# Pacing of the per-tile row gathers on the Pool queue in the edge phase

A Trainium2 kernel in raw Bass, reviewed for correctness before it was run.

## The reference

~~~python
import numpy as np
import jax
import jax.numpy as jnp
def _softmax(x, axis=-1):
    return jax.nn.softmax(x, axis=axis)
def _gelu(x):
    return jax.nn.gelu(x, approximate=True)
def _silu(x):
    return jax.nn.silu(x)
def _sigmoid(x):
    return jax.nn.sigmoid(x)
def _layernorm(x, axis=-1, eps=1e-05):
    m = jnp.mean(x, axis=axis, keepdims=True)
    v = jnp.var(x, axis=axis, keepdims=True)
    return (x - m) / jnp.sqrt(v + eps)
def _scatter_add(tgt, idx, src, axis=0):
    return tgt.at[idx].add(src)
def _segment_sum(src, seg, n):
    return jax.ops.segment_sum(src, seg, n)
kernel_name = 'mk_metaformer_d2_conv_nhwc256_r4_540b03'
def setup_inputs(seed: int=0):
    np.random.seed(seed)
    _w = jnp.asarray
    def _rec_inputs():
        import jax
        import jax.numpy as jnp
        _gk = jax.random.key(seed)
        x = -0.000125 + 0.9999 * jax.random.normal(jax.random.fold_in(_gk, 1), (8, 32, 32, 64), jnp.float32)
        return x
    x = _rec_inputs()
    def _L0_conv_setup():
        import jax, jax.numpy as jnp
        import numpy as np
        B, H, W, C = (8, 32, 32, 64)
        key = jax.random.key(seed)
        k1, k2 = jax.random.split(key)
        x = jax.random.normal(k1, (B, H, W, C), dtype=jnp.float32)
        gamma = jax.random.normal(k2, (), dtype=jnp.float32)
        return {'x': x, 'gamma': gamma}
    _L0_conv_all = _L0_conv_setup()
    _L0_conv_in = {k: v for k, v in _L0_conv_all.items() if k in ('gamma',)}
    del _L0_conv_all
    def _L0_ffn_setup():
        import jax, jax.numpy as jnp
        import numpy as np
        D_MODEL = 64
        N_EXPERTS = 16
        HIDDEN = 128
        SCALE = 0.02
        key = jax.random.key(seed)
        ks = jax.random.split(key, 5)
        x = jax.random.normal(ks[0], (4, 2048, D_MODEL), dtype=jnp.float32)
        gate_w = jax.random.normal(ks[1], (D_MODEL, N_EXPERTS), dtype=jnp.float32) * SCALE
        gate_b = jnp.zeros((N_EXPERTS,), dtype=jnp.float32)
        w1 = jax.random.normal(ks[2], (N_EXPERTS, D_MODEL, HIDDEN), dtype=jnp.float32) * SCALE
        w2 = jax.random.normal(ks[3], (N_EXPERTS, D_MODEL, HIDDEN), dtype=jnp.float32) * SCALE
        w3 = jax.random.normal(ks[4], (N_EXPERTS, HIDDEN, D_MODEL), dtype=jnp.float32) * SCALE
        return {'x': x, 'gate_w': gate_w, 'gate_b': gate_b, 'w1': w1, 'w2': w2, 'w3': w3}
    _L0_ffn_all = _L0_ffn_setup()
    _L0_ffn_in = {k: v for k, v in _L0_ffn_all.items() if k in ('gate_w', 'gate_b', 'w1', 'w2', 'w3')}
    del _L0_ffn_all
    def _L1_conv_setup():
        import jax, jax.numpy as jnp
        import numpy as np
        H_CONST = 1.0
        def binarize(w, H=H_CONST):
            return jnp.where(w >= 0, H, -H).astype(w.dtype)
        key = jax.random.key(seed)
        k1, k2 = jax.random.split(key)
        x = jax.random.normal(k1, (32, 56, 56, 64), dtype=jnp.float32)
        kernel = jax.random.normal(k2, (3, 3, 64, 64), dtype=jnp.float32) * 0.05
        return {'x': x, 'kernel': kernel}
    _L1_conv_all = _L1_conv_setup()
    _L1_conv_in = {k: v for k, v in _L1_conv_all.items() if k in ('kernel',)}
    del _L1_conv_all
    def _L1_ffn_setup():
        import jax, jax.numpy as jnp
        import numpy as np
        B, N, D = (16, 1024, 64)
        NUM_EXPERTS, TOP_K, HEADS = (4, 2, 4)
        N_EDGES = 262144
        LN_EPS = 1e-05
        def _layernorm(x, g, b):
            mu = x.mean(-1, keepdims=True)
            var = ((x - mu) ** 2).mean(-1, keepdims=True)
            return (x - mu) * jax.lax.rsqrt(var + LN_EPS) * g + b
        def _forward(x, edge_index, W_gat, att_src, att_dst, b_gat, ln_gamma, ln_beta, W1, b1, W2, b2):
            Bc, Nc, Dc = x.shape
            M = Bc * Nc
            x_flat = x.reshape(M, Dc)
            h = (x_flat @ W_gat).reshape(M, HEADS, NUM_EXPERTS)
            loops = jnp.arange(M, dtype=edge_index.dtype)
            src = jnp.concatenate([edge_index[0], loops])
            dst = jnp.concatenate([edge_index[1], loops])
            a_src = (h * att_src).sum(-1)
            a_dst = (h * att_dst).sum(-1)
            e = jax.nn.leaky_relu(a_src[src] + a_dst[dst], negative_slope=0.2)
            e_max = jax.ops.segment_max(e, dst, num_segments=M)
            ee = jnp.exp(e - e_max[dst])
            denom = jax.ops.segment_sum(ee, dst, num_segments=M)
            alpha = ee / (denom[dst] + 1e-16)
            msg = h[src] * alpha[:, :, None]
            agg = jax.ops.segment_sum(msg, dst, num_segments=M).reshape(M, HEADS * NUM_EXPERTS) + b_gat
            scores = _layernorm(agg, ln_gamma, ln_beta).reshape(M, HEADS, NUM_EXPERTS).mean(1)
            scores = scores.reshape(Bc, Nc, NUM_EXPERTS)
            topk_s, topk_i = jax.lax.top_k(scores, TOP_K)
            w = jax.nn.softmax(topk_s, axis=-1)
            out = jnp.zeros_like(x)
            for ei in range(NUM_EXPERTS):
                g = jnp.where(topk_i == ei, w, 0.0).sum(-1)
                hh = jax.nn.gelu(x @ W1[ei] + b1[ei], approximate=False)
                out = out + g[..., None] * (hh @ W2[ei] + b2[ei])
            return out
        key = jax.random.key(seed)
        ks = jax.random.split(key, 8)
        s = 0.05
        return {'x': jax.random.normal(ks[0], (B, N, D), jnp.float32), 'W_gat': jax.random.normal(ks[1], (D, HEADS * NUM_EXPERTS), jnp.float32) * s, 'att_src': jax.random.normal(ks[2], (HEADS, NUM_EXPERTS), jnp.float32) * s, 'att_dst': jax.random.normal(ks[3], (HEADS, NUM_EXPERTS), jnp.float32) * s, 'b_gat': jnp.zeros((HEADS * NUM_EXPERTS,), jnp.float32), 'ln_gamma': jnp.ones((HEADS * NUM_EXPERTS,), jnp.float32), 'ln_beta': jnp.zeros((HEADS * NUM_EXPERTS,), jnp.float32), 'W1': jax.random.normal(ks[4], (NUM_EXPERTS, D, 2 * D), jnp.float32) * s, 'b1': jnp.zeros((NUM_EXPERTS, 2 * D), jnp.float32), 'W2': jax.random.normal(ks[5], (NUM_EXPERTS, 2 * D, D), jnp.float32) * s, 'b2': jnp.zeros((NUM_EXPERTS, D), jnp.float32), 'edge_index': jax.random.randint(ks[6], (2, N_EDGES), 0, B * N, jnp.int32)}
    _L1_ffn_all = _L1_ffn_setup()
    _L1_ffn_in = {k: v for k, v in _L1_ffn_all.items() if k in ('W_gat', 'att_src', 'att_dst', 'b_gat', 'ln_gamma', 'ln_beta', 'W1', 'b1', 'W2', 'b2', 'edge_index')}
    del _L1_ffn_all
    return {'x': x, 'L0_conv_gamma': _L0_conv_in['gamma'], 'L0_ffn_gate_w': _L0_ffn_in['gate_w'], 'L0_ffn_gate_b': _L0_ffn_in['gate_b'], 'L0_ffn_w1': _L0_ffn_in['w1'], 'L0_ffn_w2': _L0_ffn_in['w2'], 'L0_ffn_w3': _L0_ffn_in['w3'], 'L1_conv_kernel': _L1_conv_in['kernel'], 'L1_ffn_W_gat': _L1_ffn_in['W_gat'], 'L1_ffn_att_src': _L1_ffn_in['att_src'], 'L1_ffn_att_dst': _L1_ffn_in['att_dst'], 'L1_ffn_b_gat': _L1_ffn_in['b_gat'], 'L1_ffn_ln_gamma': _L1_ffn_in['ln_gamma'], 'L1_ffn_ln_beta': _L1_ffn_in['ln_beta'], 'L1_ffn_W1': _L1_ffn_in['W1'], 'L1_ffn_b1': _L1_ffn_in['b1'], 'L1_ffn_W2': _L1_ffn_in['W2'], 'L1_ffn_b2': _L1_ffn_in['b2'], 'L1_ffn_edge_index': _L1_ffn_in['edge_index']}
def reference(x, L0_conv_gamma, L0_ffn_gate_w, L0_ffn_gate_b, L0_ffn_w1, L0_ffn_w2, L0_ffn_w3, L1_conv_kernel, L1_ffn_W_gat, L1_ffn_att_src, L1_ffn_att_dst, L1_ffn_b_gat, L1_ffn_ln_gamma, L1_ffn_ln_beta, L1_ffn_W1, L1_ffn_b1, L1_ffn_W2, L1_ffn_b2, L1_ffn_edge_index):
    import jax
    import jax.numpy as jnp
    def _L0_conv_ref(x, gamma):
        import jax, jax.numpy as jnp
        import numpy as np
        B, H, W, C = (8, 32, 32, 64)
        xp = jnp.transpose(x, (0, 3, 2, 1))
        b, c, w, h = xp.shape
        p = xp.reshape(b, c, w * h)
        q = jnp.swapaxes(p, 1, 2)
        s = jnp.einsum('bcn,bnd->bcd', p, q)
        m = jax.nn.softmax(s, axis=-1)
        n = jnp.einsum('bnc,bcd->bnd', q, m)
        n_new = jnp.swapaxes(n, 1, 2).reshape(b, c, w, h)
        out = gamma * n_new + xp
        return jnp.transpose(out, (0, 3, 2, 1))
    def _L0_ffn_ref(x, gate_w, gate_b, w1, w2, w3):
        import jax, jax.numpy as jnp
        import numpy as np
        D_MODEL = 64
        N_EXPERTS = 16
        HIDDEN = 128
        SCALE = 0.02
        n_experts = w1.shape[0]
        logits = jnp.einsum('bsd,de->bse', x, gate_w) + gate_b
        probs = jax.nn.softmax(logits, axis=-1)
        top_probs, top_idx = jax.lax.top_k(probs, 2)
        top_probs = top_probs / jnp.sum(top_probs, axis=-1, keepdims=True)
        dispatch = jnp.sum(jax.nn.one_hot(top_idx, n_experts, dtype=x.dtype) * top_probs[..., None], axis=-2)
        h1 = jnp.einsum('bsd,edh->bseh', x, w1)
        h2 = jnp.einsum('bsd,edh->bseh', x, w2)
        hidden = jax.nn.silu(h1) * h2
        expert_out = jnp.einsum('bseh,eho->bseo', hidden, w3)
        return jnp.einsum('bseo,bse->bso', expert_out, dispatch)
    def _L1_conv_ref(x, kernel):
        import jax, jax.numpy as jnp
        import numpy as np
        H_CONST = 1.0
        def binarize(w, H=H_CONST):
            return jnp.where(w >= 0, H, -H).astype(w.dtype)
        Wb = binarize(kernel)
        out = jax.lax.conv_general_dilated(x, Wb, window_strides=(1, 1), padding='SAME', dimension_numbers=('NHWC', 'HWIO', 'NHWC'))
        return out
    def _L1_ffn_ref(x, W_gat, att_src, att_dst, b_gat, ln_gamma, ln_beta, W1, b1, W2, b2, edge_index):
        import jax, jax.numpy as jnp
        import numpy as np
        B, N, D = (16, 1024, 64)
        NUM_EXPERTS, TOP_K, HEADS = (4, 2, 4)
        N_EDGES = 262144
        LN_EPS = 1e-05
        def _layernorm(x, g, b):
            mu = x.mean(-1, keepdims=True)
            var = ((x - mu) ** 2).mean(-1, keepdims=True)
            return (x - mu) * jax.lax.rsqrt(var + LN_EPS) * g + b
        def _forward(x, edge_index, W_gat, att_src, att_dst, b_gat, ln_gamma, ln_beta, W1, b1, W2, b2):
            Bc, Nc, Dc = x.shape
            M = Bc * Nc
            x_flat = x.reshape(M, Dc)
            h = (x_flat @ W_gat).reshape(M, HEADS, NUM_EXPERTS)
            loops = jnp.arange(M, dtype=edge_index.dtype)
            src = jnp.concatenate([edge_index[0], loops])
            dst = jnp.concatenate([edge_index[1], loops])
            a_src = (h * att_src).sum(-1)
            a_dst = (h * att_dst).sum(-1)
            e = jax.nn.leaky_relu(a_src[src] + a_dst[dst], negative_slope=0.2)
            e_max = jax.ops.segment_max(e, dst, num_segments=M)
            ee = jnp.exp(e - e_max[dst])
            denom = jax.ops.segment_sum(ee, dst, num_segments=M)
            alpha = ee / (denom[dst] + 1e-16)
            msg = h[src] * alpha[:, :, None]
            agg = jax.ops.segment_sum(msg, dst, num_segments=M).reshape(M, HEADS * NUM_EXPERTS) + b_gat
            scores = _layernorm(agg, ln_gamma, ln_beta).reshape(M, HEADS, NUM_EXPERTS).mean(1)
            scores = scores.reshape(Bc, Nc, NUM_EXPERTS)
            topk_s, topk_i = jax.lax.top_k(scores, TOP_K)
            w = jax.nn.softmax(topk_s, axis=-1)
            out = jnp.zeros_like(x)
            for ei in range(NUM_EXPERTS):
                g = jnp.where(topk_i == ei, w, 0.0).sum(-1)
                hh = jax.nn.gelu(x @ W1[ei] + b1[ei], approximate=False)
                out = out + g[..., None] * (hh @ W2[ei] + b2[ei])
            return out
        return _forward(x, edge_index, W_gat, att_src, att_dst, b_gat, ln_gamma, ln_beta, W1, b1, W2, b2)
    def _gn(v, G=32, eps=1e-05):
        B_, H_, W_, C_ = v.shape
        g = v.reshape(B_, H_, W_, G, C_ // G)
        m = jnp.mean(g, axis=(1, 2, 4), keepdims=True)
        s = jnp.var(g, axis=(1, 2, 4), keepdims=True)
        return ((g - m) / jnp.sqrt(s + eps)).reshape(v.shape)
    def _ln_c(v, eps=1e-06):
        m = jnp.mean(v, axis=-1, keepdims=True)
        s = jnp.var(v, axis=-1, keepdims=True)
        return (v - m) / jnp.sqrt(s + eps)
    def _ln_t(v, eps=1e-05):
        m = jnp.mean(v, axis=-1, keepdims=True)
        s = jnp.var(v, axis=-1, keepdims=True)
        return (v - m) / jnp.sqrt(s + eps)
    def _to_tokens(v):
        B_, H_, W_, C_ = v.shape
        return v.reshape(B_, H_ * W_, C_)
    def _from_tokens(t, like):
        return t.reshape(like.shape)
    x = x + _L0_conv_ref(_ln_c(x), L0_conv_gamma)
    t = _to_tokens(x)
    t = t + _L0_ffn_ref(_ln_t(t), L0_ffn_gate_w, L0_ffn_gate_b, L0_ffn_w1, L0_ffn_w2, L0_ffn_w3)
    x = _from_tokens(t, x)
    x = x + _L1_conv_ref(_ln_c(x), L1_conv_kernel)
    t = _to_tokens(x)
    t = t + _L1_ffn_ref(_ln_t(t), L1_ffn_W_gat, L1_ffn_att_src, L1_ffn_att_dst, L1_ffn_b_gat, L1_ffn_ln_gamma, L1_ffn_ln_beta, L1_ffn_W1, L1_ffn_b1, L1_ffn_W2, L1_ffn_b2, L1_ffn_edge_index)
    x = _from_tokens(t, x)
    return x
_drawn_inputs = setup_inputs
def setup_inputs(seed=0):
    import zlib
    import numpy as np
    out = dict(_drawn_inputs(seed))
    spreads = {'L0_ffn_gate_b': (0.0, 0.8),
     'L1_ffn_b_gat': (0.0, 0.8),
     'L1_ffn_ln_gamma': (1.0, 0.6),
     'L1_ffn_ln_beta': (0.0, 0.8),
     'L1_ffn_b1': (0.0, 0.8),
     'L1_ffn_b2': (0.0, 2.0)}
    factors = {'L0_ffn_gate_w': 8.0,
     'L0_ffn_w1': 8.0,
     'L0_ffn_w2': 8.0,
     'L0_ffn_w3': 8.0,
     'L1_ffn_W_gat': 8.0,
     'L1_ffn_att_src': 8.0,
     'L1_ffn_att_dst': 8.0,
     'L1_ffn_W1': 8.0,
     'L1_ffn_W2': 8.0}
    for name, (base, spread) in spreads.items():
        noise = np.random.default_rng([zlib.crc32(name.encode()), seed]).standard_normal(out[name].shape)
        drawn = base * np.exp(spread * noise) if base else spread * noise
        out[name] = jnp.asarray(drawn.astype(out[name].dtype))
    for name, factor in factors.items():
        out[name] = (out[name] * factor).astype(out[name].dtype)
    return out
~~~

## The kernel before

This version passed the check below.

Parts that the change does not touch are left out, as marked.

~~~python
from contextlib import ExitStack
import concourse.bass as bass
from concourse import mybir
F32 = mybir.dt.float32
BF16 = mybir.dt.bfloat16
I32 = mybir.dt.int32
U32 = mybir.dt.uint32
ALU = mybir.AluOpType
ACT = mybir.ActivationFunctionType
X = mybir.AxisListType.X
P = 128
B, HW_, C = 8, 1024, 64
N = B * HW_
T = N // P
E = 262144
EC = E // P
SRC_BITS = 13
KEY_ONE = 1 << 28
BEYOND = KEY_ONE | 0x7FF0 << SRC_BITS
FIELDS = 1 << 15
BLK = 64
ROW = 24
HEADS, NE = 4, 4
Q = HEADS * (NE + 1)
FAR = -3.0e38
NONE = -1.0e30
# ... lines 27 to 36 left out
class Arena:
# ... lines 38 to 40 left out
    def sb(self, name, shape, dt=F32):
        return self.ctx.enter_context(self.nc.sbuf_tensor(f"{self.phase}_{name}", shape, dt))
    def ps(self, name, shape):
        return self.ctx.enter_context(self.nc.psum_tensor(f"{self.phase}_{name}", shape, F32))
    def sem(self, name):
        self.sems.append(self.nc.alloc_semaphore(f"{self.phase}_{name}"))
# ... lines 47 to 103 left out
class Sort:
    ROUND = 4 * P
    ROUNDS = EC // ROUND
    STAGES = range(12, 19)
    HALF = EC // 2
    HALF_ROUNDS = ROUNDS // 2
    SPLIT = 3
    WHOLE = 11 - SPLIT
    WANTS = 4 * len(STAGES)
# ... lines 113 to 285 left out
def two_weights(dve, st, a, name, out, tops, masks, gap, gap_exp, gap_ready, exp_ready, nth=0):
    G, K = out.shape[1], out.shape[2]
# ... lines 288 to 296 left out
TB = T // B
EARLY_TILES = 20
# ... lines 299 to 310 left out
CAP = N + P
NTILES = 2 * T + 15
SPARE_ROWS = 16 * CAP
ROWX = 3 * C // 2 + 2
class Pick:
# ... lines 316 to 327 left out
    def masks_of(self, dve, st, values):
        G, K = self.G, self.K
# ... lines 330 to 376 left out
def mixture(nc, gamma, gate_w, gate_b, x_sb, x_in, ident, upper, sort, weights, x_rows, y_rows, keys):
    K, H, ws, u3 = weights.K, weights.H, weights.ws, weights.u3
    XB, YB = 8, 4
    with ExitStack() as ctx:
# ... lines 381 to 491 left out
        STAGES = len(sort.STAGES)
# ... lines 493 to 843 left out
            def tiles_to(end):
                nonlocal made
                for n in range(made, end):
                    if n == 0:
                        load_expert(0)
                        turn_x(0)
                        turn_x(1)
                        hide(0)
                    if n + 2 < NTILES:
                        turn_x(n + 2)
                    if n + 1 < NTILES:
                        load_expert(n + 1)
                        hide(n + 1)
                    if n > 0:
                        combine(n - 1)
                made = end
            for s in range(STAGES):
                for q in range(4):
                    tiles_to(sort.due(NTILES, sort.wanted_at(s, q)))
                    for r in range(sort.HALF_ROUNDS):
                        sort.turn_round(pe, turn_banks, ident, s, q, r)
            tiles_to(NTILES)
            combine(NTILES - 1)
    return a.sems
class Starts:
    def __init__(self, nc, a, keys_dram):
        self.nc, self.keys_dram = nc, keys_dram
        self.at_f = a.sb("starts_at_f", [P, 1])
        self.step_f = a.sb("starts_step_f", [P, 1])
        self.turns_i = a.sb("starts_turns_i", [1, 1], I32)
    def alloc(self, a):
        self.part = a.sb("part", [P, 2], I32)
        self.field = a.sb("field", [P, 2])
        self.field_i = a.sb("field_i", [P, 2], I32)
        self.upper_half = a.sb("upper_half", [P, 1])
        self.ahead = a.sb("ahead", [P, 1])
        self.tops = a.sb("tops", [P, P])
        self.less = a.sb("less", [P, EC], BF16)
        self.lane = a.sb("lane", [P, 2])
        self.lane_i = a.sb("lane_i", [P, 2], U32)
        self.rows = a.sb("lane_rows", [P, 2, EC])
        self.inside = a.sb("inside", [P, 2])
        self.ends = a.sb("ends", [P, 2])
        self.count = a.sb("count", [P, 1])
        self.count_i = a.sb("count_i", [P, 2], I32)
        self.count_f = a.sb("count_f", [P, 2])
        self.turns = a.sb("turns", [P, 1])
        self.most = a.sb("most", [1, 1])
        self.numbered = a.sem("bounds_numbered")
        self.tops_in = a.sem("lane_tops_in")
        self.steps = a.sem("starts_steps")
        self.lanes_ready = a.sem("lanes_ready")
        self.rows_in = a.sem("lane_rows_in")
        self.turns_ready = a.sem("turns_ready")
        self.turns_turned = a.sem("turns_turned")
    def load(self, dma):
        with self.nc.allow_non_contiguous_dma(reason="a value per lane"):
            tops = self.keys_dram[0:E].rearrange("(l c) -> c l", c=EC)[EC - 1, :]
            dma.dma_start(self.tops[:, :], tops.partition_broadcast(P)).then_inc(self.tops_in, 16)
    def gather(self, pool):
        pool.iota(self.part[:, :], pattern=[[1, 2]], base=0, channel_multiplier=1).then_inc(self.numbered, 1)
        pool.wait_ge(self.lanes_ready, 1)
        for n in range(2):
            gather(pool, self.rows[:, n, :], self.keys_dram[0:E].rearrange("(l c) -> l c", c=EC), self.lane_i[:, n:n + 1],
                   self.rows_in)
        pool.wait_ge(self.rows_in, 32)
    def find_lanes(self, dve):
        self.st = st = Steps(dve, self.steps)
        dve.wait_ge(self.numbered, 1)
        st.link(dve.tensor_copy(self.field[:, :], self.part[:, :]))
        st.link(dve.tensor_scalar(self.upper_half[:, :], self.field[:, 0:1], float(P // 2), None, ALU.is_ge))
        st.link(dve.tensor_scalar(self.ahead[:, :], self.field[:, 0:1], float(P // 2), float(P // 2), ALU.max, ALU.subtract))
        st.link(dve.tensor_scalar(self.ahead[:, :], self.ahead[:, :], float(P), None, ALU.mult))
        st.link(dve.tensor_scalar(self.field[:, :], self.field[:, :], float(P // 2), float(P), ALU.min, ALU.mult))
        st.mark(dve.scalar_tensor_tensor(self.field[:, 1:2], self.upper_half[:, :], float(N), self.field[:, 1:2],
                                         ALU.mult, ALU.add))
        st.link(dve.tensor_scalar(self.step_f[:, :], self.upper_half[:, :], float(N - P), float(P), ALU.mult, ALU.add))
        st.link(dve.tensor_copy(self.field_i[:, :], self.field[:, :]))
        st.link(dve.tensor_scalar(self.field_i[:, :], self.field_i[:, :], SRC_BITS, KEY_ONE, ALU.logical_shift_left,
                                  ALU.bitwise_or))
        dve.wait_ge(self.tops_in, 16)
        for n in range(2):
            st.link(dve.tensor_scalar(self.less[:, 0:P], self.tops[:, :], self.bound(n), None, ALU.is_lt))
            st.link(dve.tensor_reduce(self.lane[:, n:n + 1], self.less[:, 0:P], X, ALU.add))
        st.link(dve.tensor_scalar(self.lane[:, :], self.lane[:, :], float(P - 1), None, ALU.min))
        dve.tensor_copy(self.lane_i[:, :], self.lane[:, :]).then_inc(self.lanes_ready, 1)
    def bound(self, n):
        return self.field_i[:, n:n + 1].bitcast(F32)
    def count_inside(self, dve):
        st = self.st
        dve.wait_ge(self.rows_in, 32)
        for n in range(2):
            st.link(dve.tensor_scalar(self.less[:, :], self.rows[:, n, :], self.bound(n), None, ALU.is_lt))
            st.link(dve.tensor_reduce(self.inside[:, n:n + 1], self.less[:, :], X, ALU.add))
        st.link(dve.scalar_tensor_tensor(self.ends[:, :], self.lane[:, :], float(EC), self.inside[:, :], ALU.mult, ALU.add))
        st.link(dve.tensor_tensor(self.at_f[:, :], self.ends[:, 0:1], self.ahead[:, :], ALU.add))
        st.mark(dve.tensor_scalar(self.at_f[:, :], self.at_f[:, :], float(E), None, ALU.min))
        st.link(dve.tensor_tensor(self.count[:, :], self.ends[:, 1:2], self.ends[:, 0:1], ALU.subtract))
        st.mark(dve.tensor_scalar(self.count_f[:, 0:1], self.count[:, :], float(P - 1), None, ALU.add))
        st.link(dve.tensor_scalar(self.count_f[:, 1:2], self.count[:, :], float(N - 1), None, ALU.add))
        st.link(dve.tensor_copy(self.count_i[:, :], self.count_f[:, :]))
        st.mark(dve.tensor_scalar(self.count_i[:, 0:1], self.count_i[:, 0:1], 7, None, ALU.logical_shift_right))
        st.link(dve.tensor_scalar(self.count_i[:, 1:2], self.count_i[:, 1:2], 13, None, ALU.logical_shift_right))
        st.link(dve.tensor_copy(self.count_f[:, :], self.count_i[:, :]))
        st.link(dve.tensor_tensor(self.turns[:, :], self.count_f[:, 1:2], self.count_f[:, 0:1], ALU.subtract))
        st.link(dve.tensor_tensor(self.turns[:, :], self.turns[:, :], self.upper_half[:, :], ALU.mult))
        dve.tensor_tensor(self.turns[:, :], self.turns[:, :], self.count_f[:, 0:1], ALU.add).then_inc(self.turns_ready, 1)
    def turn(self, pe, bank, ident):
        pe.wait_ge(self.turns_ready, 1)
        pe.transpose(bank[0:1, 0:P], self.turns[:, :], ident[:, :]).then_inc(self.turns_turned, 1)
    def most_turns(self, dve, bank):
        st = self.st
        dve.wait_ge(self.turns_turned, 1)
        st.link(dve.tensor_reduce(self.most[:, :], bank[0:1, 0:P], X, ALU.max))
        st.link(dve.tensor_scalar(self.most[:, :], self.most[:, :], 1.0, None, ALU.max))
        st.link(dve.tensor_copy(self.turns_i[:, :], self.most[:, :]))
GROUPS = 4
GB = T // GROUPS
GC = GB * HEADS
TURN_STEPS = 104
class LastWeights:
    def __init__(self, a, W_gat, W1):
        self.W_gat, self.W1 = W_gat, W1
        self.K, self.H = W1.shape[0], W1.shape[2]
        F = HEADS * NE
        self.wg = a.sb("wg", [P, F])
        self.wgs = [a.sb(f"wg_part{n}", [P, F], BF16) for n in range(3)]
        self.u1 = a.sb("u1", [P, self.K * self.H])
        self.us = [a.sb(f"u1_part{n}", [P, self.K * self.H], BF16) for n in range(3)]
        self.left = a.sb("left", [P, self.K * self.H])
        self.loaded = a.sem("last_weights_in")
        self.parted = a.sem("last_weights_split")
    def load(self, sp):
        for half in range(2):
            sp.dma_start(self.wg[half * C:(half + 1) * C, :], self.W_gat).then_inc(self.loaded, 16)
            sp.dma_start(self.u1[half * C:(half + 1) * C, :].rearrange("c (e h) -> c e h", e=self.K),
                         self.W1.rearrange("e c h -> c e h")).then_inc(self.loaded, 16)
    def split(self, dve):
        dve.wait_ge(self.loaded, 64)
        st = Steps(dve, self.parted)
        for w, parts in ((self.wg, self.wgs), (self.u1, self.us)):
            split_weights(dve, st, w[:, :], self.left[:, 0:w.shape[1]], [parts[0][:, :], parts[1][:, :]], parts[2][:, :])
def convolve(nc, kernel_w, x_sb, stacks, ident, starts, last_weights, landing, y_rows, spent):
    S = 32
    PAD = S + 2
    with ExitStack() as ctx:
        a = Arena(nc, ctx, "convolve")
        starts.alloc(a)
        y = a.sb("y", [P, TB, C])
        parts = a.sb("parts", [P, TB, 3, C])
        y4 = a.sb("y4", [P, TB, C])
        parts4 = a.sb("parts4", [P, TB, 3, C])
        rough = a.sb("rough", [P, TB, C], BF16)
        padded = a.sb("padded", [P, 2, 3, PAD, S], BF16)
        cw = a.sb("cw", [P, 9 * C])
        signs = a.sb("signs", [P, 2, 9 * C], BF16)
        n2 = Norm(a, "n2", TB, C, 1e-6)
        n3 = Norm(a, "n3", TB, C, 1e-5)
        turned = [a.ps(f"turned{n}", [P, TB * P]) for n in range(2)]
        conv = a.ps("conv", [P, TB * C])
        turns_ps = a.ps("turns_ps", [P, 512])
        loaded = a.sem("weights_in")
        signed = a.sem("signs_ready")
        steps2 = a.sem("n2_steps")
        steps3 = a.sem("n3_steps")
        normed2 = a.sem("normed2")
        normed3 = a.sem("normed3")
        y_ready = a.sem("y_ready")
        y_turned = a.sem("y_turned")
        padded_ready = a.sem("padded_ready")
        conv_ready = a.sem("conv_ready")
        y4_ready = a.sem("y4_ready")
        y4_turned = a.sem("y4_turned")
        y4_copied = a.sem("y4_copied")
        outs_in = [a.sem(f"outs_in{b}") for b in range(B)]
        outs_added = a.sem("outs_added")
        block = ctx.enter_context(nc.Block())
        @block.gpsimd
        def _(pool):
            nc.clear_and_free_semaphores(spent)
            starts.gather(pool)
        @block.sync
        def _(sp):
            for b in range(B):
                for c in range(2):
                    rows = y_rows[c * N + b * TB * P:c * N + (b + 1) * TB * P, :].rearrange("(t p) c -> p t c", p=P)
                    sp.dma_start(landing[:, b * TB:(b + 1) * TB, c, :], rows).then_inc(outs_in[b], 16)
            for half in range(2):
                sp.dma_start(cw[half * C:(half + 1) * C, :].rearrange("c (a d) -> c a d", d=C),
                             kernel_w.rearrange("a b c d -> c (a b) d")).then_inc(loaded, 16)
            last_weights.load(sp)
            starts.load(sp)
        @block.vector
        def _(dve):
            dve.sem_inc(y4_copied, 2)
            dve.sem_inc(y4_turned, 2)
            dve.wait_ge(loaded, 32)
            st = Steps(dve, signed)
            st.link(dve.tensor_scalar(cw[:, :], cw[:, :], 0.0, None, ALU.is_ge))
            st.mark(dve.tensor_scalar(signs[:, 0, :], cw[:, :], 2.0, -1.0, ALU.mult, ALU.add))
            st.mark(dve.tensor_scalar(signs[C:P, 1, :], cw[C:P, :], 2.0, -1.0, ALU.mult, ALU.add))
            st.mark(dve.memset(signs[0:C, 1, :], 0.0))
            st.link(dve.memset(padded[:, :, :, :, :], 0.0))
            spare = dve.alloc_register(f"dve_spare_{a.phase}"), signed, 5
            def before(b):
                st = LoopSteps(dve, steps2, b, 12)
                n2.vector(dve, st, y[:, :, :], x_sb[:, bass.ds(b * TB, TB), :], b, normed2)
                split_rows(dve, st, y, rough, parts, y_ready)
                st.end()
            def behind(b):
                st = LoopSteps(dve, steps3, b, 13)
                xb = x_sb[:, bass.ds(b * TB, TB), :]
                dve.wait_ge(conv_ready, b + 1)
                st.link_apart(dve.tensor_tensor(xb, xb, conv[:, :].rearrange("p (t c) -> p t c", t=TB), ALU.add), spare)
                n3.vector(dve, st, y4[:, :, :], xb, b, normed3)
                dve.wait_ge(y4_turned, 2 * b + 2)
                split_rows(dve, st, y4, rough, parts4, y4_ready)
                st.end()
            def image(b):
                dve.wait_ge(y_turned, 2 * b + 2)
                before(b + 1)
                dve.wait_ge(y_ready, b + 2)
                behind(b)
            st = Steps(dve, outs_added)
            def add_outs(b):
                tiles = slice(b * TB, (b + 1) * TB)
                dve.wait_ge(outs_in[b], 32)
                for c in range(2):
                    st.link(dve.tensor_tensor(x_sb[:, tiles, :], x_sb[:, tiles, :], landing[:, tiles, c, :], ALU.add))
            add_outs(0)
            before(0)
            for b in range(1, B):
                add_outs(b)
            with dve.Fori(0, B // 2) as b:
                image(b)
            starts.find_lanes(dve)
            with dve.Fori(B // 2, B - 1) as b:
                image(b)
            dve.wait_ge(y_ready, B)
            behind(B - 1)
            last_weights.split(dve)
# ... lines 1085 to 1146 left out
def publish(nc, last_weights, att_src, att_dst, b1, W2, b2, stacks, eo, ident, rows, ad_sb, table, edge_sums, edge_tops):
    K, H, wgs, us = last_weights.K, last_weights.H, last_weights.wgs, last_weights.us
    F = HEADS * NE
    G = 4 * P
    GROUPS = N // G
    LAG = 2
# ... lines 1153 to 1279 left out
            sp.dma_start(u2[:, :, :], W2.rearrange("e h c -> h e c")).then_inc(loaded, 16)
            sp.dma_start(ub2[:, :], b2.rearrange("e c -> (e c)").partition_broadcast(P)).then_inc(loaded, 16)
            sp.wait_ge(node_steps, marks["rows"])
            sp.dma_start(table.rearrange("(t p) k -> p t k", p=P), rows[:, :, :]).then_inc(stored, 16)
            sp.wait_ge(stored, 16)
def edges(nc, keys_dram, table, starts, ident, ad_sb, sums, tops, times):
    with ExitStack() as ctx:
        a = Arena(nc, ctx, "edges")
        part_i = a.sb("part_i", [P, T], I32)
        block_f = a.sb("block_f", [P, T])
        node_i = a.sb("node_i", [P, P], I32)
        node16 = a.sb("node16", [P, P], BF16)
        ident16 = a.sb("ident16", [P, P], BF16)
        one16 = a.sb("one16", [P, 1], BF16)
        zero16 = a.sb("zero16", [P, P], BF16)
        spread = a.sb("spread", [T, T, HEADS], BF16)
        spread_far = a.sb("spread_far", [T, T, HEADS], BF16)
        ad_parts = a.sb("ad_parts", [P, 3, T, HEADS], BF16)
        ad_left = a.sb("ad_left", [P, T, HEADS])
        krow = a.sb("krow", [P, P])
        at_i = a.sb("at_i", [P, 1], U32)
        src = a.sb("src", [P, T], I32)
        field_t = a.sb("field_t", [P, P], I32)
        local = a.sb("local", [P, T])
        local16 = a.sb("local16", [P, T, 2], BF16)
        last_n = a.sb("last_n", [P, T], I32)
        last_n16 = a.sb("last_n16", [P, T, 2], BF16)
        last_b = a.sb("last_b", [P, T], I32)
        last_b16 = a.sb("last_b16", [P, T, 2], BF16)
        field_r = a.sb("field_r", [T, P], I32)
        flags = a.sb("flags", [T, P + 1], BF16)
        rows = a.sb("rows", [P, T, ROW])
        hot = [a.sb(f"hot{g}", [P, GB, P], BF16) for g in range(GROUPS)]
        hotT = [a.sb(f"hotT{n}", [P, GB * P], BF16) for n in range(2)]
        hot_last = [a.sb(f"hot_last{n}", [P, GB, P], BF16) for n in range(2)]
        hot_block = [a.sb(f"hot_block{n}", [P, GB, T], BF16) for n in range(2)]
        raw = a.sb("raw", [P, GB, HEADS])
        score = a.sb("score", [P, GB, HEADS])
        fresh = [a.sb(f"fresh{n}", [GC, 2, P]) for n in range(2)]
        high = a.sb("high", [GC, P])
        ends = a.sb("ends", [GC, P])
        left = a.sb("left", [P, GC])
        end_parts = a.sb("end_parts", [P, 3, GC], BF16)
        none = a.sb("none", [P, GB])
        found = a.sb("found", [P, GB, HEADS])
        now = a.sb("now", [P, GC])
        fall = a.sb("fall", [P, GC])
        decay = a.sb("decay", [P, GB, HEADS])
        left2 = a.sb("left2", [P, GC])
        now_parts = a.sb("now_parts", [P, 3, GC], BF16)
        gap = a.sb("gap", [P, GC])
        weight = a.sb("weight", [P, GB, HEADS])
        term = a.sb("term", [P, GB * Q])
        term_parts = a.sb("term_parts", [P, 3, GB * Q], BF16)
        hot_ps = [a.ps(f"hot_ps{n}", [P, 512]) for n in range(2)]
        spread_ps = a.ps("spread_ps", [GC, 512])
        side = a.ps("side", [P, 512])
        chain = a.ps("chain", [P, 512])
        keys_ps = a.ps("keys_ps", [P, 512])
        times_ps = a.ps("times_ps", [P, 512])
        node_ps = a.ps("node_ps", [P, 512])
        ad_ps, seen_ps = side[:, 0:GC], side[:, GC:GC + GB]
        score_ps = side[0:GC, P:2 * P]
        end_ps, found_ps, now_ps = (chain[:, n * GC:(n + 1) * GC] for n in range(3))
        sum_ps = chain[:, 3 * GC:3 * GC + GB * Q]
        numbered = a.sem("numbered")
        first = a.sem("first_steps")
        steps = a.sem("steps")
        at_ready = a.sem("at_ready")
        keys_in = a.sem("keys_in")
        keys_turned = a.sem("keys_turned")
        src_ready = [a.sem(f"src_ready{n}") for n in range(2)]
        rows_in = [a.sem(f"rows_in{g}") for g in range(GROUPS)]
        rows_read = a.sem("rows_read")
        flags_ready = a.sem("flags_ready")
        hot_ready = a.sem("hot_ready")
        hot_turned = a.sem("hot_turned")
        hot_copied = a.sem("hot_copied")
        side_ready = a.sem("side_ready")
        last_ready = a.sem("last_ready")
        score_ready = a.sem("score_ready")
        flags_spread = a.sem("flags_spread")
        fresh_ready = a.sem("fresh_ready")
        score_turned = a.sem("score_turned")
        ends_ready = a.sem("ends_ready")
        ends_turned = a.sem("ends_turned")
        end_parts_ready = a.sem("end_parts_ready")
        found_ready = a.sem("found_ready")
        fall_ready = a.sem("fall_ready")
        decay_ready = a.sem("decay_ready")
        now_parts_ready = a.sem("now_parts_ready")
        now_ready = a.sem("now_ready")
        gap_ready = a.sem("gap_ready")
        weight_ready = a.sem("weight_ready")
        term_parts_ready = a.sem("term_parts_ready")
        sum_ready = a.sem("sum_ready")
        closed = a.sem("times_closed")
        block = ctx.enter_context(nc.Block())
        key_elements = keys_dram.rearrange("(n a) -> n a", a=1)
        LAST = GROUPS - 1
        def tiles(g):
            return slice(g * GB, (g + 1) * GB)
        def split(dve, st, parts, value, rest, ready):
            st.link(dve.tensor_copy(parts[:, 0, :], value))
            st.link(dve.tensor_tensor(rest, value, parts[:, 0, :], ALU.subtract))
            st.link(dve.tensor_copy(parts[:, 1, :], rest))
            st.link(dve.tensor_tensor(rest, rest, parts[:, 1, :], ALU.subtract))
            dve.tensor_copy(parts[:, 2, :], rest).then_inc(ready, 1)
        @block.gpsimd
        def _(pool):
            pool.iota(part_i[:, :], pattern=[[P, T]], base=0, channel_multiplier=0).then_inc(numbered, 1)
            pool.iota(node_i[:, :], pattern=[[1, P]], base=0, channel_multiplier=0).then_inc(numbered, 1)
            turns = pool.value_load(starts.turns_i[0:1, 0:1], min_val=1, max_val=EC)
            pool.wait_ge(at_ready, 1)
            gather(pool, krow[:, :], key_elements, at_i[:, :], keys_in)
            spare = pool.alloc_register("pool_spare_edges"), numbered, 2
            with pool.Fori(0, turns) as k:
                for g in range(GROUPS):
                    wait_apart(pool, src_ready[g // LAST], k + 1, spare)
                    wait_apart(pool, rows_read, k * GROUPS + (g + 1), spare)
                    for t in range(g * GB, (g + 1) * GB):
                        gather(pool, rows[:, t, :], table, src[:, t:t + 1].bitcast(U32), rows_in[g])
                    if g == 0:
                        wait_apart(pool, at_ready, k + 2, spare)
                        gather(pool, krow[:, :], key_elements, at_i[:, :], keys_in)
            wait_apart(pool, keys_in, turns * 16 + 16, spare)
            for g in range(GROUPS):
                wait_apart(pool, rows_in[g], turns * (16 * GB), spare)
        @block.vector
        def _(dve):
            dve.sem_inc(rows_read, GROUPS)
            turns = dve.value_load(starts.turns_i[0:1, 0:1], min_val=1, max_val=EC)
            st = Steps(dve, first)
            st.link(dve.tensor_copy(at_i[:, :], starts.at_f[:, :]))
            dve.sem_inc(at_ready, 1)
            dve.wait_ge(numbered, 2)
            st.mark(dve.tensor_copy(block_f[:, :], part_i[:, :]))
            st.link(dve.tensor_copy(node16[:, :], node_i[:, :]))
            st.mark(dve.tensor_copy(node_ps[:, 0:P], node16[:, :]))
            st.mark(dve.tensor_copy(ident16[:, :], ident[:, :]))
            st.mark(dve.memset(one16[:, :], 1.0))
            st.mark(dve.memset(zero16[:, :], 0.0))
            st.mark(dve.tensor_copy(spread[:, :, :], per_channel(ident[0:T, 0:T], HEADS)))
            st.mark(dve.tensor_scalar(spread_far[:, :, :], per_channel(ident[0:T, 0:T], HEADS), FAR, None, ALU.mult))
            st.mark(dve.memset(flags[:, 0:1], 1.0))
            st.link(dve.memset(flags[:, P:P + 1], 1.0))
            st.link(dve.tensor_copy(ad_left[:, :, :], ad_sb[:, :, :]))
            for n in range(3):
                st.link(dve.tensor_copy(ad_parts[:, n, :, :], ad_left[:, :, :]))
                if n < 2:
                    st.link(dve.tensor_tensor(ad_left[:, :, :], ad_left[:, :, :], ad_parts[:, n, :, :], ALU.subtract))
            keys_i = keys_ps[:, 0:P].bitcast(I32)
            def place_sources(st, part, ready):
                st.link(dve.tensor_scalar(src[:, part], keys_i[:, part], N - 1, None, ALU.bitwise_and))
                dve.sem_inc(ready, 1)
            def place_fields(st):
                st.link(dve.tensor_scalar(field_t[:, :], keys_i, SRC_BITS, FIELDS - 1, ALU.logical_shift_right,
                                          ALU.bitwise_and))
                st.mark(dve.tensor_tensor(local[:, :], field_t[:, 0:T], block_f[:, :], ALU.subtract))
                st.mark(dve.tensor_scalar(last_n[:, :], field_t[:, T:2 * T], P - 1, None, ALU.bitwise_and))
                st.link(dve.tensor_scalar(last_b[:, :], field_t[:, T:2 * T], 7, None, ALU.logical_shift_right))
                st.mark(dve.tensor_scalar(local16[:, :, :], per_channel(local[:, :], 2), 255.0, None, ALU.min))
                st.mark(dve.tensor_copy(last_n16[:, :, :], per_channel(last_n[:, :], 2)))
                st.link(dve.tensor_scalar(last_b16[:, :, :], per_channel(last_b[:, :], 2), float(T), 255.0, ALU.subtract, ALU.min))
            def place_flags(st):
                st.link(dve.tensor_scalar(field_r[:, :], krow[0:T, :].bitcast(I32), SRC_BITS, FIELDS - 1,
                                          ALU.logical_shift_right, ALU.bitwise_and))
                dve.tensor_tensor(flags[:, 1:P], field_r[:, 1:P], field_r[:, 0:P - 1], ALU.not_equal)\
                    .then_inc(flags_ready, 1)
            def step_keys(st):
                st.link(dve.tensor_tensor(starts.at_f[:, :], starts.at_f[:, :], starts.step_f[:, :], ALU.add))
                st.link(dve.tensor_scalar(starts.at_f[:, :], starts.at_f[:, :], float(E), None, ALU.min))
                dve.tensor_copy(at_i[:, :], starts.at_f[:, :]).then_inc(at_ready, 1)
            def equal_to(to, numbers, n, which):
                return dve.tensor_tensor(to[:, :, :].rearrange("p t (n two) -> p t n two", two=2),
                                         numbers[:, 0:n].rearrange("p (n two) -> p n two", two=2).unsqueeze(1)
                                         .to_broadcast([P, GB, n // 2, 2]),
                                         which.unsqueeze(2).to_broadcast([P, GB, n // 2, 2]), ALU.is_equal)
            def one_hot(g):
                equal_to(hot[g], node_ps, P, local16[:, tiles(g), :]).then_inc(hot_ready, 1)
            def one_hot_last(st, g):
                st.mark(equal_to(hot_last[g % 2], node_ps, P, last_n16[:, tiles(g), :]))
                equal_to(hot_block[g % 2], node_ps, T, last_b16[:, tiles(g), :]).then_inc(last_ready, 1)
            dve.wait_ge(keys_turned, 1)
            place_sources(st, slice(0, LAST * GB), src_ready[0])
            place_sources(st, slice(LAST * GB, T), src_ready[1])
            place_fields(st)
            place_flags(st)
            step_keys(st)
            one_hot(0)
            one_hot_last(st, 0)
            done = st.n
            with dve.Fori(0, turns) as k:
                st = LoopSteps(dve, steps, k, TURN_STEPS)
                def at(g, ahead=0):
                    return k * GROUPS + (g + 1 + ahead)
                def add_sums(g):
                    dve.wait_ge(sum_ready, at(g))
                    now_sums = sums[:, tiles(g), :]
                    st.link(dve.tensor_tensor(now_sums, now_sums, sum_ps.rearrange("p (t q) -> p t q", q=Q), ALU.add))
                for g in range(GROUPS):
                    nxt = (g + 1) % GROUPS
                    mine = rows[:, tiles(g), :]
                    dve.wait_ge(side_ready, at(g))
                    dve.wait_ge(rows_in[g], k * (16 * GB) + 16 * GB)
                    st.link(dve.tensor_tensor(raw[:, :, :], mine[:, :, Q:ROW],
                                              ad_ps.rearrange("p (t h) -> p t h", h=HEADS), ALU.add))
                    dve.scalar_tensor_tensor(score[:, :, :], raw[:, :, :], 0.2, raw[:, :, :], ALU.mult, ALU.max)\
                        .then_inc(score_ready, 1)
                    if g > 0:
                        add_sums(g - 1)
                    if g == LAST - 1:
                        dve.wait_ge(keys_turned, k + 2)
                        place_sources(st, slice(0, LAST * GB), src_ready[0])
                    if g == LAST:
                        place_sources(st, slice(LAST * GB, T), src_ready[1])
                        place_fields(st)
                    dve.wait_ge(fresh_ready, at(g))
                    dve.wait_ge(score_turned, at(g))
                    st.link(dve.tensor_tensor_scan(high[:, :], fresh[g % 2][:, 0, :], score_ps, 0.0, ALU.add, ALU.max))
                    dve.tensor_tensor(ends[:, :], high[:, :], fresh[g % 2][:, 1, :], ALU.mult).then_inc(ends_ready, 1)
                    if g == LAST:
                        place_flags(st)
                        step_keys(st)
                    dve.wait_ge(ends_turned, at(g))
                    split(dve, st, end_parts, end_ps, left[:, :], end_parts_ready)
                    one_hot(nxt)
                    st.link(dve.tensor_scalar(none[:, :], seen_ps, 0.5, FAR, ALU.is_lt, ALU.mult))
                    dve.wait_ge(found_ready, at(g))
                    st.link(dve.tensor_tensor(found[:, :, :], found_ps.rearrange("p (t h) -> p t h", h=HEADS),
                                              per_channel(none[:, :], HEADS), ALU.add))
                    old = tops[:, tiles(g), :].rearrange("p t h -> p (t h)")
                    st.link(dve.tensor_tensor(now[:, :], found[:, :, :].rearrange("p t h -> p (t h)"), old, ALU.max))
                    dve.tensor_tensor(fall[:, :], old, now[:, :], ALU.subtract).then_inc(fall_ready, 1)
                    split(dve, st, now_parts, now[:, :], left2[:, :], now_parts_ready)
                    dve.wait_ge(fall_ready, at(g))
                    st.mark(dve.tensor_copy(old, now[:, :]))
                    one_hot_last(st, nxt)
                    dve.wait_ge(now_ready, at(g))
                    st.link(dve.scalar_tensor_tensor(gap[:, :], now_ps, -1.0, score[:, :, :].rearrange("p t h -> p (t h)"),
                                                     ALU.mult, ALU.add))
# ... lines 1521 to 1634 left out
def route(nc, b_gat, ln_gamma, ln_beta, table, edge_sums, edge_tops, times, ad_sb, x_sb, eo, out_dram):
    F = HEADS * NE
    PARTS = 1
    TP = T // PARTS
# ... lines 1639 to 1737 left out
def build(nc, x, gamma, gate_w, gate_b, w1, w2, w3, kernel_w, W_gat, att_src, att_dst, b_gat, ln_gamma, ln_beta,
          W1, b1, W2, b2, edge_index, out):
    keys_dram = nc.dram_tensor("keys_dram", (E + P,), F32).ap()
    table = nc.dram_tensor("table", (N, ROW), F32).ap()
    x_rows = nc.dram_tensor("x_rows", (SPARE_ROWS + P, ROWX), F32).ap()
    y_rows = nc.dram_tensor("y_rows", (2 * N, C), F32).ap()
# ... lines 1744 to 1773 left out
_INS = ["x", "L0_conv_gamma", "L0_ffn_gate_w", "L0_ffn_gate_b", "L0_ffn_w1", "L0_ffn_w2", "L0_ffn_w3",
        "L1_conv_kernel", "L1_ffn_W_gat", "L1_ffn_att_src", "L1_ffn_att_dst", "L1_ffn_b_gat", "L1_ffn_ln_gamma",
        "L1_ffn_ln_beta", "L1_ffn_W1", "L1_ffn_b1", "L1_ffn_W2", "L1_ffn_b2", "L1_ffn_edge_index"]
_OUTS = [((B, 32, 32, C), "float32")]
def kernel(**inputs):
# ... lines 1779 to 1784 left out
    for name in _INS:
        a = _np.ascontiguousarray(inputs[name])
        arrays[f"in_{name}_dram"] = a
        args.append(nc.dram_tensor(f"in_{name}_dram", a.shape, _mybir.dt.from_np(a.dtype), kind="ExternalInput").ap())
    for i, (shape, dtype) in enumerate(_OUTS):
        dt = _mybir.dt.from_np(_np.dtype(dtype))
        args.append(nc.dram_tensor(f"out_{i}_dram", shape, dt, kind="ExternalOutput").ap())
# ... lines 1792 to 1796 left out
~~~

## The change

In the edge phase, Pool fetches the table rows of each group as sixteen indirect gathers, which used to be issued back to back. The new version bounds how many of a group's gathers are outstanding with a constant, `FLYING = 2`. Before gather `n` is issued, Pool waits until the group's completion semaphore accounts for all but the last issued gather. The vector engine's consumption, the key prefetch and the closing waits stay as they were.

~~~diff
--- before.py
+++ after.py
@@ -960,8 +960,9 @@
 GROUPS = 4
 GB = T // GROUPS
 GC = GB * HEADS
 TURN_STEPS = 104
+FLYING = 2
 class LastWeights:
     def __init__(self, a, W_gat, W1):
         self.W_gat, self.W1 = W_gat, W1
         self.K, self.H = W1.shape[0], W1.shape[2]
@@ -1396,9 +1397,12 @@
             with pool.Fori(0, turns) as k:
                 for g in range(GROUPS):
                     wait_apart(pool, src_ready[g // LAST], k + 1, spare)
                     wait_apart(pool, rows_read, k * GROUPS + (g + 1), spare)
-                    for t in range(g * GB, (g + 1) * GB):
+                    for n in range(GB):
+                        t = g * GB + n
+                        if n >= FLYING:
+                            wait_apart(pool, rows_in[g], k * (16 * GB) + 16 * (n - FLYING + 1), spare)
                         gather(pool, rows[:, t, :], table, src[:, t:t + 1].bitcast(U32), rows_in[g])
                     if g == 0:
                         wait_apart(pool, at_ready, k + 2, spare)
                         gather(pool, krow[:, :], key_elements, at_i[:, :], keys_in)
~~~

## The check

The check is the build for the chip, then a run in the instruction-level simulator with its race detector on. The run must end, and the outputs must be finite and agree with the reference within bounds. The ways it can end:

A. it passes
B. a data race: two accesses to the same memory (SBUF, PSUM or DRAM) that nothing orders, a PSUM bank conflict among them
C. a semaphore race: a wait that different increments can meet, or an increment or clear that is not ordered with a wait and can change what the wait sees
D. deadlock or hang: instructions wait on each other for ever, whether the build finds the cycle, the simulator stops, or the run times out
E. NaN or inf turns up in an output or on the way
F. wrong values: finite, but they differ from the reference by more than the check allows
G. a read of memory that was never written or still holds another tile's data, or an access out of bounds
H. the build refuses the kernel: no space, an operand or instruction that the hardware rules do not allow, or a check of the builder such as low-precision accumulation
I. the chip stops the program with an error

## The review, before the run

**Sizes.** N = 8192 gives T = 64, and GROUPS = 4 gives GB = 16. Each trip of the Pool loop issues 16 gathers per group. All of them increment the same `rows_in[g]`, by 16 each on completion, so a trip adds 256. `t = g * GB + n` covers the same tiles as before, so source offsets and destination slices are unchanged.

**Deadlock.** Before gather n, Pool has issued n gathers of this group and trip, so the semaphore will reach k·256 + 16n. The new wait asks for k·256 + 16(n−1). The largest is n = 15, which asks for 224 with 240 already issued. Pool waits only on its own earlier DMAs, and these depend on nothing issued later. `krow` is now issued later in the trip, but it still follows group 0 and its `at_ready` wait. No new cycle appears.

**Data in `rows`.** A slice is overwritten only after `wait_apart(pool, rows_read, k * GROUPS + (g + 1), spare)`, as before. The vector engine reads a group only after `dve.wait_ge(rows_in[g], k * (16 * GB) + 16 * GB)`. That threshold equals everything issued on the semaphore so far, so no mix of completions can meet it early. Trip k+1 cannot add to the count before that, because `rows_read` gates it. The gathers of one group write disjoint slices. `src` is guarded by `src_ready` as before.

**The semaphore `rows_in[g]` at the new wait.** This place deserves the least trust:

`wait_apart(pool, rows_in[g], k * (16 * GB) + 16 * (n - FLYING + 1), spare)`

- Take k = 0, g = 0, n = 2. Gathers 0 and 1 have both been issued with nothing between them, and both add to `rows_in[0]`. The wait asks for 16 while 32 are on the way.
- Gather 0 may supply the 16, or gather 1 may, or on the chip a mixture of their engine completions may.
- At n = 3 the wait asks for 32 with 48 issued. Gather 1 or 2 may still be open, and since the first wait did not identify which gather finished, so may gather 0.
- This recurs for n = 2 to 15, so 14 times per group and 56 times per trip.

Issuing both DMAs from the Pool queue does not settle it. The Trainium skill's "DMA: Bandwidth & Descriptors" says that completion is not ordered between DMAs of one queue. It also warns that a wait at a multiple of 16 can pass on a later DMA's increments when two in flight share one semaphore, and it asks for one semaphore per in-flight slot.

No data read hangs on the new wait, since it only throttles. Values would therefore stay right even if a different gather met it. A detector that judges waits by which increments can satisfy them still has an ambiguous wait here.

The surrounding code avoids this shape. `outs_in` has one semaphore per image and is waited on at its full 32. `rows_in` is split by group. `keys_in` has one gather outstanding at a time, because `at_ready` advances only after the earlier keys were turned. The closing waits use full totals. The old kernel, as far as it is shown, never waited on a partial count of concurrent DMAs.

**Other points.** The wait expression has the same form as the vector engine's, and `spare` is reused in sequence on one engine. The extra waits lengthen a trip but do not make it endless. Shapes, dtypes, PSUM use and arithmetic are untouched. Nothing new is read uninitialised.

The remaining hope for a pass is that the simulator treats completions of one Pool queue as ordered. With `FLYING = 1`, or with alternating semaphores each waited on at its full count, the question would not arise.

A 0.21, B 0.03, C 0.70, D 0.02, E 0.005, F 0.01, G 0.005, H 0.015, I 0.005.

Forecast: C.

## The result

The version failed with a semaphore race.

~~~text
SemaphoreRace: Pool (I-15638) waits for semaphore $130 edges_rows_in0 >= 16, which can be met by Pool (I-15626) (incremented it to 16) and also by Pool (I-15629) (incremented it to 32): on hardware the wait may pass after either.
~~~

## The repair

A later version passed the same check. Against the failing version:

~~~diff
--- before.py
+++ after.py
@@ -956,18 +956,19 @@
         dve.wait_ge(self.turns_turned, 1)
         st.link(dve.tensor_reduce(self.most[:, :], bank[0:1, 0:P], X, ALU.max))
         st.link(dve.tensor_scalar(self.most[:, :], self.most[:, :], 1.0, None, ALU.max))
         st.link(dve.tensor_copy(self.turns_i[:, :], self.most[:, :]))
 GROUPS = 4
 GB = T // GROUPS
 GC = GB * HEADS
 TURN_STEPS = 104
 FLYING = 2
+PER = GB // FLYING
 class LastWeights:
     def __init__(self, a, W_gat, W1):
         self.W_gat, self.W1 = W_gat, W1
         self.K, self.H = W1.shape[0], W1.shape[2]
         F = HEADS * NE
         self.wg = a.sb("wg", [P, F])
         self.wgs = [a.sb(f"wg_part{n}", [P, F], BF16) for n in range(3)]
         self.u1 = a.sb("u1", [P, self.K * self.H])
         self.us = [a.sb(f"u1_part{n}", [P, self.K * self.H], BF16) for n in range(3)]
@@ -1344,19 +1345,19 @@
         end_ps, found_ps, now_ps = (chain[:, n * GC:(n + 1) * GC] for n in range(3))
         sum_ps = chain[:, 3 * GC:3 * GC + GB * Q]
         numbered = a.sem("numbered")
         first = a.sem("first_steps")
         steps = a.sem("steps")
         at_ready = a.sem("at_ready")
         keys_in = a.sem("keys_in")
         keys_turned = a.sem("keys_turned")
         src_ready = [a.sem(f"src_ready{n}") for n in range(2)]
-        rows_in = [a.sem(f"rows_in{g}") for g in range(GROUPS)]
+        rows_in = [[a.sem(f"rows_in{g}_{n}") for n in range(FLYING)] for g in range(GROUPS)]
         rows_read = a.sem("rows_read")
         flags_ready = a.sem("flags_ready")
         hot_ready = a.sem("hot_ready")
         hot_turned = a.sem("hot_turned")
         hot_copied = a.sem("hot_copied")
         side_ready = a.sem("side_ready")
         last_ready = a.sem("last_ready")
         score_ready = a.sem("score_ready")
         flags_spread = a.sem("flags_spread")
@@ -1394,27 +1395,29 @@
             pool.wait_ge(at_ready, 1)
             gather(pool, krow[:, :], key_elements, at_i[:, :], keys_in)
             spare = pool.alloc_register("pool_spare_edges"), numbered, 2
             with pool.Fori(0, turns) as k:
                 for g in range(GROUPS):
                     wait_apart(pool, src_ready[g // LAST], k + 1, spare)
                     wait_apart(pool, rows_read, k * GROUPS + (g + 1), spare)
                     for n in range(GB):
                         t = g * GB + n
+                        landed = rows_in[g][n % FLYING]
                         if n >= FLYING:
-                            wait_apart(pool, rows_in[g], k * (16 * GB) + 16 * (n - FLYING + 1), spare)
-                        gather(pool, rows[:, t, :], table, src[:, t:t + 1].bitcast(U32), rows_in[g])
+                            wait_apart(pool, landed, k * (16 * PER) + 16 * (n // FLYING), spare)
+                        gather(pool, rows[:, t, :], table, src[:, t:t + 1].bitcast(U32), landed)
                     if g == 0:
                         wait_apart(pool, at_ready, k + 2, spare)
                         gather(pool, krow[:, :], key_elements, at_i[:, :], keys_in)
             wait_apart(pool, keys_in, turns * 16 + 16, spare)
             for g in range(GROUPS):
-                wait_apart(pool, rows_in[g], turns * (16 * GB), spare)
+                for landed in rows_in[g]:
+                    wait_apart(pool, landed, turns * (16 * PER), spare)
         @block.vector
         def _(dve):
             dve.sem_inc(rows_read, GROUPS)
             turns = dve.value_load(starts.turns_i[0:1, 0:1], min_val=1, max_val=EC)
             st = Steps(dve, first)
             st.link(dve.tensor_copy(at_i[:, :], starts.at_f[:, :]))
             dve.sem_inc(at_ready, 1)
             dve.wait_ge(numbered, 2)
             st.mark(dve.tensor_copy(block_f[:, :], part_i[:, :]))
@@ -1479,19 +1482,20 @@
                     return k * GROUPS + (g + 1 + ahead)
                 def add_sums(g):
                     dve.wait_ge(sum_ready, at(g))
                     now_sums = sums[:, tiles(g), :]
                     st.link(dve.tensor_tensor(now_sums, now_sums, sum_ps.rearrange("p (t q) -> p t q", q=Q), ALU.add))
                 for g in range(GROUPS):
                     nxt = (g + 1) % GROUPS
                     mine = rows[:, tiles(g), :]
                     dve.wait_ge(side_ready, at(g))
-                    dve.wait_ge(rows_in[g], k * (16 * GB) + 16 * GB)
+                    for landed in rows_in[g]:
+                        dve.wait_ge(landed, k * (16 * PER) + 16 * PER)
                     st.link(dve.tensor_tensor(raw[:, :, :], mine[:, :, Q:ROW],
                                               ad_ps.rearrange("p (t h) -> p t h", h=HEADS), ALU.add))
                     dve.scalar_tensor_tensor(score[:, :, :], raw[:, :, :], 0.2, raw[:, :, :], ALU.mult, ALU.max)\
                         .then_inc(score_ready, 1)
                     if g > 0:
                         add_sums(g - 1)
                     if g == LAST - 1:
                         dve.wait_ge(keys_turned, k + 2)
                         place_sources(st, slice(0, LAST * GB), src_ready[0])
~~~

## Which parts matter

Each of these was run through the same check:

- only the part of the repair at lines 965 to 965 (from `class LastWeights:`) of the failing version: failed with a semaphore race, as before

## Why

The fault is the wait added inside the gather loop, together with the single semaphore per group on which every gather still counts:

`wait_apart(pool, rows_in[g], k * (16 * GB) + 16 * (n - FLYING + 1), spare)`

`gather(pool, rows[:, t, :], table, src[:, t:t + 1].bitcast(U32), rows_in[g])`

In the first trip (k = 0), Pool issues the gathers n = 0 and n = 1 of group 0 with no wait between them. Each adds 16 to `rows_in[0]` on completion. Before n = 2 Pool waits for 16 · (2 − 2 + 1) = 16, while 32 are on the way.

Threshold 16 on `rows_in[0]` occurs nowhere else. Later waits of that trip ask for 32 and more, and the next trip starts from 256. So the reported wait is the one at n = 2 of the first trip. The two instructions named, "incremented it to 16" and "incremented it to 32", are the semaphore's first two increments, which belong to gathers 0 and 1. No wait orders one gather's completion before the other's, so the count 16 does not say which of them landed.

The same arithmetic holds for n = 3 to 15: n gathers are issued and the wait asks for 16 · (n − 1). With n = 2 that is 14 such waits per group and 56 per trip. The tool reported one. No run shows what it would say about the others.

The repair gives each group `FLYING` semaphores and picks one with `landed = rows_in[g][n % FLYING]`. The wait becomes `k * (16 * PER) + 16 * (n // FLYING)`, with PER = 16 // 2 = 8.

- At n = 2 Pool waits for 16 on lane 0. Only gather 0 has been issued on it.
- At n = 3 it waits for 16 on lane 1, where only gather 1 has been issued.
- At n = 4 it waits for 32 on lane 0, from gathers 0 and 2. Gather 2 was issued only after gather 0 had completed.

Within a trip, every wait in the gather loop therefore asks for all that has been issued on its semaphore, and a lane has at most one gather in flight. Two gathers may still fly together, one per lane. This cures the ambiguity rather than hiding it, because a passed wait now names the gather that landed.

Between trips, the first two gathers of a group have only the waits on `src_ready` and `rows_read` before them, and of these `rows_read` is the one meant to hold them until the group's rows have been read. The vector engine now waits for both lanes at `k * (16 * PER) + 16 * PER`, which is the trip's whole total of 128 per lane. The lines that increment `rows_read` are left out above.

The vector wait and the closing waits in the failing version already asked for full totals and were not ambiguous. They change only because `rows_in[g]` has become a list and the totals are split in two.

The constant `PER = GB // FLYING` alone was run and failed with the same race, as expected of a value that nothing yet uses. The other parts were not run one by one. They depend on each other, since the nested `rows_in` breaks any use that is left as it was.

A smaller change would be `FLYING = 1`: the wait before gather n would then ask for 16n with exactly 16n issued. It gives up the overlap of two gathers, and it is not run. Whether the paced gathers are faster or slower than the old burst is not shown either.

## On a chip

On a chip the wait could pass while gather 0 is still open, because, as the Trainium skill's "DMA: Bandwidth & Descriptors" says, increments of two DMAs in flight that share a semaphore can fill one count together. By the lines shown, the effect would be a throttle that no longer holds the open gathers of a group to two: the vector engine's read of `rows` there comes after the full total, so no wrong value follows from those lines. Whether anything else relies on the bound of two is not shown.

## The review in hindsight

The review named the cause and the letter. The step that decided it was to put numbers into the new wait at k = 0, g = 0, n = 2: "The wait asks for 16 while 32 are on the way." The tool's message reports exactly that wait, with the increments to 16 and to 32 as the two that can meet it.

It also kept apart the two questions that this change invites one to merge. It found that values stay right, because consumption waits for the full total, and still held the wait itself to be ambiguous. The alternating semaphores it offered at the end are the form that the repair took.

One statement was firmer than the page allows: that `rows_read` gates the next trip. The increments of `rows_read` are in lines left out, and only Pool's wait and the opening `dve.sem_inc(rows_read, GROUPS)` can be read. The forecast did not depend on it.

## What to carry to other kernels

When a change adds a wait on part of a count, work out how much has been issued on that semaphore by then. If more is on the way than the wait asks for, and the increments come from DMAs in flight together, the wait does not say which one landed, even when they come from one queue. To keep several in flight, give each in-flight slot its own semaphore and wait for everything issued on it. A wait that guards no data and only paces the issue is held to the same rule by the race detector.
